# A change to a kernel

A Trainium2 kernel in raw Bass. Each change is traced through the code before it is run; then its result is given, and at the end why.

## The inputs

From the reference program:

~~~python
kernel_name = 'mk_seq_postln_d1_jaxref_r8_6734e9'
~~~

The reference program's inputs, by name, type and shape:

~~~text
L0_attn_x: float32 [8, 256, 128]
L0_attn_Wq: float32 [128, 128]
L0_attn_bq: float32 [128]
L0_attn_Wk: float32 [128, 8]
L0_attn_bk: float32 [8]
L0_attn_Wv: float32 [128, 8]
L0_attn_bv: float32 [8]
L0_attn_Wo: float32 [128, 128]
L0_attn_bo: float32 [128]
L0_ffn_g1: float32 [128]
L0_ffn_g2: float32 [128]
L0_ffn_wq: float32 [128, 1024]
L0_ffn_wk: float32 [128, 256]
L0_ffn_wv: float32 [128, 256]
L0_ffn_wo: float32 [1024, 128]
L0_ffn_router_w: float32 [128, 8]
L0_ffn_router_b: float32 [8]
L0_ffn_w1: float32 [8, 128, 256]
L0_ffn_w2: float32 [8, 128, 256]
L0_ffn_w3: float32 [8, 256, 128]
~~~

## The kernel

This version passes the check below. Parts that the changes do not touch are left out, as marked.

~~~python
from contextlib import ExitStack
import numpy as np
import concourse.bass as bass
from concourse import mybir
F32 = mybir.dt.float32
F32R = mybir.dt.float32r
BF16 = mybir.dt.bfloat16
ALU = mybir.AluOpType
ACT = mybir.ActivationFunctionType
AX = mybir.AxisListType
P = 128
NB, T, C = 8, 256, 128
NT = T // P
NTILES = NB * NT
H = 16
DA = C // H
DB = 64
HKV = 4
G = H // HKV
E, HID = 8, 256
CAP = NB * T // E
EPS_LN, EPS_RMS = 1e-5, 1e-6
NEG = -1e30
NG = 512
SLOTS = 2 * CAP
ROUTED = NTILES - NT
FINAL = [(0, ROUTED // 2), (ROUTED // 2, ROUTED), (ROUTED, NTILES)]
PARTS = [(0, ROUTED - NT), (ROUTED - NT, ROUTED), (ROUTED, NTILES)]
QA = DA * (H + 1)
QB = (H + HKV) * DB
DIAG0, OFF, DIAG1 = 0, 1, 2
BLOCKS = {DIAG0: (0, 0), OFF: (0, 1), DIAG1: (1, 1)}
CHUNKS = [(DIAG0, 0), (DIAG0, 1), (OFF, 0), (DIAG1, 0), (OFF, 1), (DIAG1, 1)]
KINDS_A = [DIAG0, OFF, DIAG1]
CHUNKS_A = [(kind, half) for kind in KINDS_A for half in range(2)]
NCH = len(CHUNKS)
ORDER = [("TA", "tv0"), ("TA", "tv1"), ("MA", "am0"), ("MA", "am1"), ("MB", "bm0"), ("MB", "bm1"),
# ... lines 38 to 47 left out
AHEAD = {"PA": 4, "MA": 3, "SA": 3, "TA": 2, "PB": 2, "MB": 1, "SB": 0, "TB": -1}
FIRST = -AHEAD["PA"]
def stages(step):
    return {x for x, a in AHEAD.items() if 0 <= step + a < NB}
# ... lines 52 to 69 left out
    def add(self, step, name):
        self.at[step, name] = len(self.at)
    def bank(self, step, name):
        return self.at[step, name] % self.banks
    def full(self, step, name):
        return self.at[step, name] + 1
    def freed(self, step, name):
        return self.at[step, name] // self.banks
RING = Ring(4)
def consts():
    pos = np.arange(T, dtype=np.float32).reshape(NT, P)
    def freq(d, n):
        return (np.float32(1.0) / np.float32(10000.0) ** (np.arange(0, d, 2, dtype=np.float32) / np.float32(d)))
# ... lines 83 to 87 left out
    ang = (pos[:, :, None] * fb[None, None, :]).astype(np.float32)
    cb = np.concatenate([np.cos(ang), np.cos(ang)], -1)
    sb = np.concatenate([-np.sin(ang), np.sin(ang)], -1)
    rot = np.concatenate([x.transpose(1, 0, 2).reshape(P, -1) for x in (ca, sa, cb, sb)], 1)
    p = np.arange(P)
    tri = (p[:, None] <= p[None, :]).astype(np.float32)
    iota = np.tile(np.arange(E, dtype=np.float32), (P, 1))
# ... lines 95 to 100 left out
    by_key = by_query.T.copy()
    top_row = np.zeros((P, P))
    top_row[0] = 1.0
    b = np.concatenate([np.eye(P), add_row, by_query, by_key, np.ones((P, P)), tri, top_row], 1)
    return f, b.astype(np.float32).astype(np.dtype("bfloat16"))
ROT = NT * DA * 2 + NT * DB * 2
CF_ID, CF_ROT, CF_IOTA, CF_DOWN, CF_ONES = 0, P, P + ROT, P + ROT + E, P + ROT + 2 * E
CF_BASE, CF_SPARE = CF_ONES + P, CF_ONES + P + 2 * E
CF = CF_SPARE + NTILES
CB_ID, CB_ADD, CB_QMASK, CB_KMASK, CB_ONES, CB_TRI, CB_TOP = (P * i for i in range(7))
CB = 7 * P
WB_IN = 16 * 8
CHAIN_A, CHAIN_B = 2 * NT + 4, 2 + 4
E_A, E_B = len(CHUNKS_A), len(CHUNKS)
RG = P // 4
NROW = 3 * DA
HA = H + 1
HK = HID // P
GT = NG // P
W_IN = 16 * 9
def build(nc, x, Wq, bq, Wk, bk, Wv, bv, Wo, bo, g1, g2, wq, wk, wv, wo, router_w, router_b,
          w1, w2, w3, cf, cb, out):
    with ExitStack() as ctx:
        inv_dram = nc.dram_tensor("inv_dram", (2 * H, P), F32, kind="Internal").ap()
        xs_dram = nc.dram_tensor("xs_dram", (E * SLOTS + NB * T, C), F32, kind="Internal").ap()
        ys_dram = nc.dram_tensor("ys_dram", (E * SLOTS, C), F32, kind="Internal").ap()
        def of_expert(dram, e):
            return dram[SLOTS * e:SLOTS * (e + 1), :].rearrange("(p j) c -> p (j c)", p=P)
        def sb(name, shape, dt=F32):
            return ctx.enter_context(nc.sbuf_tensor(name, shape, dt))
        def psum(name, shape):
            return ctx.enter_context(nc.psum_tensor(name, shape, F32))
        def sem(name):
            return ctx.enter_context(nc.semaphore(name))
        ps_st = psum("ps_st", [P, 2, 2, 512])
        ps_r = psum("ps_r", [P, RING.banks, 512])
        cft = sb("cft", [P, CF])
        cbt = sb("cbt", [P, CB], BF16)
        ident = cft[:, CF_ID:CF_ID + P]
        ones_f = cft[:, CF_ONES:CF_ONES + P]
        rot_a = cft[:, CF_ROT:CF_ROT + 2 * NT * DA].rearrange("p (k t d) -> p k t d", k=2, t=NT)
        rot_b = cft[:, CF_ROT + 2 * NT * DA:CF_ROT + ROT].rearrange("p (k t d) -> p k t d", k=2, t=NT)
        tri = cbt[:, CB_TRI:CB_TRI + P]
        iota = cft[:, CF_IOTA:CF_IOTA + E]
        down = cft[:, CF_DOWN:CF_DOWN + E]
        base = cft[:, CF_BASE:CF_BASE + 2 * E].rearrange("p (k e) -> p k e", k=2)
        spare = cft[:, CF_SPARE:CF_SPARE + NTILES]
        ident_b = cbt[:, CB_ID:CB_ID + P]
        add_row = cbt[:, CB_ADD:CB_ADD + P]
        qmask = cbt[:, CB_QMASK:CB_QMASK + P]
        kmask = cbt[:, CB_KMASK:CB_KMASK + P]
        top_row = cbt[:, CB_TOP:CB_TOP + P]
        wa = sb("wa", [P, QA + DA])
        ba = sb("ba", [P, QA + DA])
        woa = sb("woa", [P, C])
        boa = sb("boa", [P, C])
        first_row = sb("first_row", [P, P])
# ... lines 158 to 177 left out
        kdiag = [b[:, 0:4 * T].rearrange("p (j b t) -> p j b t", j=HKV // 2, b=2) for b in kbuf]
# ... lines 179 to 195 left out
        va = [sb(f"va{u}", [P, NT, RG]) for u in range(2)]
# ... lines 197 to 201 left out
        qz = flat2[:, 0:NT * H * RG].rearrange("p (t h r) -> p t h r", t=NT, h=H)
# ... lines 203 to 205 left out
        w3s = flat0[:, 0:E * HID // P * C].rearrange("p (e k c) -> p e k c", e=E, k=HID // P)
        zeros = flat1[:, 0:GT * C]
        xe, xgT, ysb = (qkr[:, :, :].rearrange("p t n -> p (t n)")[:, 2 * NG * i:2 * NG * (i + 1)]
                        .rearrange("p (a n) -> p a n", a=2) for i in range(3))
# ... lines 210 to 220 left out
            def __init__(self, name):
                self.ss, self.v, self.ln, self.r0, self.a, self.r = (
                    sb(f"{name}_{x}", [P, NT]) for x in ("ss", "v", "ln", "r0", "a", "r"))
# ... lines 224 to 245 left out
        froot = sb("froot", [P, 3, NTILES])
        oh_in, e_in, chain_r = sem("oh_in"), sem("e_in"), sem("chain_r")
        up_full = sem("up_full")
        a_in = sem("a_in")
        prod_e = sem("prod_e")
        hid_in = sem("hid_in")
        zx_in, z_dma, sc_in, sc_dma = sem("zx_in"), sem("z_dma"), sem("sc_in"), sem("sc_dma")
        xe_in = [sem("xe_in0"), sem("xe_in1")]
        ys_dma = [sem("ys_dma0"), sem("ys_dma1")]
        yg_in = [sem("yg_in0"), sem("yg_in1")]
        chain_f, fin_in = sem("chain_f"), sem("fin_in")
        inv_sb = sem("inv_sb")
        w_in = sem("w_in")
        wb_in = sem("wb_in")
        w12_in, w3_in = sem("w12_in"), sem("w3_in")
        wo_in = sem("wo_in")
        x0_in, x_in = sem("x0_in"), sem("x_in")
        prep = sem("prep")
        zeroed = sem("zeroed")
        full = sem("full")
        free = [sem(f"free{b}") for b in range(RING.banks)]
        sc_a, sc_b = sem("sc_a"), sem("sc_b")
        probs_a, probs_b = sem("probs_a"), sem("probs_b")
        xn_in = sem("xn_in")
        prod_in = sem("prod_in")
# ... lines 271 to 293 left out
        def pt_b(kind):
            return pt[:, kind % 2]
        def pt_a(kind):
            return pt[:, 2 + kind % 2]
        def counted(part):
            lo, hi = PARTS[part]
            return ps_r[:, RING.bank(NB, f"cnt{part}"), 0:2 * (hi - lo) * E] \
                .rearrange("p (k t e) -> p k t e", k=2, t=hi - lo)
        def emptied(eng, s, name):
            eng.wait_ge(free[RING.bank(s, name)], RING.freed(s, name) + 1)
        def filled(eng, s, name):
            eng.wait_ge(full, RING.full(s, name))
            return RING.bank(s, name)
        block = ctx.enter_context(nc.Block())
        @block.sync
        def _(sp):
            nc.sync.dma_start(cft[:, :], cf).then_inc(w_in, 16)
            nc.sync.dma_start(wa[:, 0:C], Wq).then_inc(w_in, 16)
            nc.sync.dma_start(wa[:, C:C + DA], Wk).then_inc(w_in, 16)
            nc.sync.dma_start(wa[:, C + DA:], Wv).then_inc(w_in, 16)
            nc.sync.dma_start(cbt[:, :], cb).then_inc(w_in, 16)
            sp.wait_ge(prep, 1)
            for i, b in enumerate((bq, bk, bv)):
                lo = [0, C, C + DA][i]
                nc.sync.dma_start(ba[0:1, lo:lo + b.shape[0]], b[None, :]).then_inc(w_in, 16)
            nc.sync.dma_start(boa[0:1, :], bo[None, :]).then_inc(w_in, 16)
            nc.sync.dma_start(woa[:, :], Wo).then_inc(wo_in, 16)
            sp.wait_ge(zx_in, 1)
            nc.sync.dma_start(xs_dram[0:E * SLOTS, :].rearrange("(e p j) c -> p e (j c)", e=E, p=P),
                              zeros.unsqueeze(1).broadcast_to([P, E, GT * C])).then_inc(z_dma, 16)
            def divisors(s):
                sp.wait_ge(inv_sb, s)
                nc.sync.dma_start(inv_dram, sums[:, :]).then_inc(i_dma, 16)
                sp.wait_ge(i_dma, 16 * s)
                for b in range(2):
                    nc.sync.dma_start(oT[DB * b:DB * (b + 1)].rearrange("p k t g c -> p (k t g c)"),
                                      inv_dram[H * b:H * (b + 1), :].rearrange("(o h) c -> o (h c)", o=1)
                                      .broadcast_to([DB, H * P])) \
                        .then_inc(b_dma, 16)
            def row_of_max_a(s, t):
                emptied(sp, s, f"nm{t}")
                rows = qta[NROW::RG, :, P * t:P * (t + 1)]
                nc.sync.dma_start(rows.bitcast(F32), nega[t][:, :].bitcast(F32)).then_inc(r_dma[t], 16)
            for s in range(FIRST, NB):
                on = stages(s)
                if s + AHEAD["TA"] == NB:
                    sp.wait_ge(x1_in, NB)
                    nc.sync.dma_start(w1s, w1.rearrange("e c h -> c e h")).then_inc(w12_in, 16)
                    nc.sync.dma_start(w2s, w2.rearrange("e c h -> c e h")).then_inc(w12_in, 16)
                if "TB" in on:
                    divisors(s)
                if "MA" in on:
                    row_of_max_a(s, 0)
                if "SB" in on:
                    emptied(sp, s, "sm1")
                    for b in range(2):
                        nc.sync.dma_start(sums[H * b:H * (b + 1), :], smb[RG * b::DB].rearrange("p t c -> p (t c)")) \
                            .then_inc(s_dma, 16)
                if "MA" in on:
                    row_of_max_a(s, 1)
                if "MB" in on:
                    emptied(sp, s, "nmT")
                    for t in range(NT):
                        nc.sync.dma_start(nrow[0:1, :, P * t:P * (t + 1)],
                                          negmax[H * t:H * (t + 1), :]).then_inc(n_dma, 16)
            sp.wait_ge(oT_in, 1 + NB - 1)
            nc.sync.dma_start(w3s, w3.rearrange("e (k p) c -> p e k c", p=P)).then_inc(w3_in, 16)
            divisors(NB)
            def load(e):
                if e < 2:
                    sp.wait_ge(sc_dma, 16 * ROUTED)
                else:
                    filled(sp, NB, f"xg{e - 2}")
                nc.sync.dma_start(xe[:, e % 2, :], of_expert(xs_dram, e)).then_inc(xe_in[e % 2], 16)
            def keep(e):
                emptied(sp, NB, f"dn{e}")
                nc.sync.dma_start(of_expert(ys_dram, e), ysb[:, e % 2, :]).then_inc(ys_dma[e % 2], 16)
            load(0)
            load(1)
            for e in range(E):
                if e + 2 < E:
                    load(e + 2)
                keep(e)
            for i, (lo, hi) in enumerate(FINAL):
                sp.wait_ge(fin_in, i + 1)
                nc.sync.dma_start(out.rearrange("b (t p) c -> p (b t) c", p=P)[:, lo:hi, :],
                                  z_all[:, lo:hi, :]).then_inc(out_dma, 16)
            sp.wait_ge(out_dma, 16 * len(FINAL))
        @block.gpsimd
        def _(pool):
            nc.gpsimd.memset(zeros, 0.0).then_inc(zx_in, 1)
            nc.gpsimd.memset(ba[:, :], 0.0)
            nc.gpsimd.memset(boa[:, :], 0.0).then_inc(prep, 1)
            nc.gpsimd.memset(first_row[:, :], 0.0).then_inc(zeroed, 1)
            nc.gpsimd.memset(oT[:, 0, 0, 0, 0:1], 0.0).then_inc(oT_in, 1)
            nc.gpsimd.memset(kz[:, :, :], 0.0).then_inc(zeroed, 1)
            for u in range(2):
                nc.gpsimd.memset(va[u][:, :, :], 0.0).then_inc(zeroed, 1)
            nc.gpsimd.memset(qz[:, :, :, :], 0.0).then_inc(prep, 1)
            pool.wait_ge(zeroed, 4)
            nc.gpsimd.memset(first_row[0:1, :], 1.0)
            nc.gpsimd.memset(kz[:, :, :].rearrange("p t (a r) -> p t a r", a=4)[:, :, :, NROW], 1.0)
            for u in range(2):
                nc.gpsimd.memset(va[u][:, :, DA:DA + 1], 1.0)
            pool.wait_ge(w_in, W_IN)
            nc.gpsimd.tensor_copy(nrow[:, :, :].rearrange("p h (t c) -> p (h t) c", t=NT),
                                  kmask.unsqueeze(1).broadcast_to([P, H * NT, P])).then_inc(prep, 1)
            for u in range(2):
                nc.gpsimd.memset(kdiag[u][:, :, :, :].bitcast(F32), 0.0).then_inc(zeroed, 1)
            def spread_a(n):
                pool.wait_ge(chain_k, n + 1)
                both = qkr_a[:, :, 0:QA].rearrange("p t (h d) -> p t h d", d=DA)
                high = hr[:, :, :].bitcast(F32).rearrange("p t (h d) -> p t h d", d=DA)
                nc.gpsimd.tensor_tensor(qz[:, :, :, 2 * DA:3 * DA], both[:, :, 0:H, :], high[:, :, 0:H, :],
                                        ALU.subtract)
                for i in range(2):
                    nc.gpsimd.tensor_copy(qz[:, :, :, DA * i:DA * (i + 1)], high[:, :, 0:H, :])
                places = kz[:, :, :].rearrange("p t (a r) -> p t a r", a=4)
                one, hi_k = (x[:, :, H:, :].broadcast_to([P, NT, 4, DA]) for x in (both, high))
                for i in (0, 2):
                    nc.gpsimd.tensor_copy(places[:, :, :, DA * i:DA * (i + 1)], hi_k)
                nc.gpsimd.tensor_tensor(places[:, :, :, DA:2 * DA], one, hi_k, ALU.subtract).then_inc(kz_in, 1)
            def add_rotary(s, t):
                for i in range(3):
                    emptied(pool, s, f"p{t}{i}")
                    w = 512 if i < 2 else HKV * DB
                    part = qkr[:, t, 512 * i:512 * i + w]
                    nc.gpsimd.tensor_tensor(part, part, prod[:, (3 * t + i) % 2, 0:w], ALU.add).then_inc(add_in, 1)
            def scatter(part):
                lo, hi = PARTS[part]
                pool.wait_ge(xfa_in, hi // NT)
                pool.wait_ge(sc_in, part + 1)
                pool.wait_ge(z_dma, 16)
                for i in range(lo, hi):
                    nc.gpsimd.indirect_dma_start(xs_dram[:, :], bass.IndirectOffsetOnAxis(sidx[:, i:i + 1], 0),
                                                 xf_all[:, i, :], None).then_inc(sc_dma, 16)
            for s in range(FIRST, NB):
                on, u, m = stages(s), s % 2, s - 1
                if "TB" in on:
                    pool.wait_ge(b_dma, 32 * s)
                    for k in range(HKV // 2):
                        ins = nc.gpsimd.tensor_tensor(
                            oT[:, k], pvb[1 - u][:, k, :, :].rearrange("p t (g c) -> p t g c", g=G), oT[:, k], ALU.mult)
                    ins.then_inc(oT_in, 1)
                if "PB" in on:
                    add_rotary(s, 0)
                    add_rotary(s, 1)
                if "PA" in on:
                    spread_a(s + AHEAD["PA"])
                if "PB" in on:
                    pool.wait_ge(add_in, 6 * (s + 2) + 6)
                    if "SB" in on:
                        pool.wait_ge(full, RING.full(s, "sm1"))
                    nc.gpsimd.tensor_copy(vb[u][:, :, :, :].rearrange("p t k d -> p t (k d)"), qkr[:, :, QB:]) \
                        .then_inc(v_in, 1)
                if "TB" in on:
                    if s == NB - 1:
                        scatter(0)
                    pool.wait_ge(xf_in, m + 1)
                    nc.gpsimd.tensor_copy(xf_all[:, NT * m:NT * (m + 1), :], xf[:, :, :]).then_inc(xfa_in, 1)
            scatter(1)
            for i in range(2):
                pool.wait_ge(ys_dma[i], 16 * (E // 2))
            for i in range(ROUTED):
                nc.gpsimd.indirect_dma_start(yg[:, i, :], None, ys_dram[:, :],
                                             bass.IndirectOffsetOnAxis(gidx[:, i:i + 1], 0)) \
                    .then_inc(yg_in[i // (ROUTED // 2)], 16)
        @block.tensor
        def _(pe):
            order = iter(RING.at)
            def fill(s, name):
                assert next(order) == (s, name)
                b, f = RING.bank(s, name), RING.freed(s, name)
                if f > 0:
                    pe.wait_ge(free[b], f)
                return ps_r[:, b, :]
            def mask_rows(s, name, i):
                o = fill(s, name)
                heads = 4 if i < 4 else 2
                o = o.rearrange("p (h k) -> p h k", h=heads)
                nc.tensor.matmul(o[:, :, P * (i >= 4):], ident_b, qmask.unsqueeze(1).broadcast_to([P, heads, P]),
                                 start=True, stop=False, skip_group_check=True)
                return o
            def turn_x(s, name, x):
                o = fill(s, name)
                for t in range(NT):
                    mm = nc.tensor.transpose(o[:, P * t:P * (t + 1)], x[:, t, :], ident)
                mm.then_inc(full, 1)
            pe.wait_ge(prep, 3)
            pe.wait_ge(wo_in, 16)
            pe.wait_ge(w_in, W_IN)
            def project_out_a(s):
                for t in range(NT):
                    o = fill(s, f"ao{t}")
                    if t == 0:
                        emptied(pe, s, "ot0")
                        emptied(pe, s, "ot1")
                    nc.tensor.matmul(o[:, 0:C], oTa[:, P * t:P * (t + 1)], woa[:, :], start=True, stop=False)
                    nc.tensor.matmul(o[:, 0:C], first_row[:, :], boa[:, :], start=False, stop=True).then_inc(full, 1)
            def scores_a(s, c):
                n = s + AHEAD["SA"]
                kind = KINDS_A[c]
# ... lines 496 to 510 left out
            def values_a(s, qt):
# ... lines 512 to 517 left out
                for i, (kind, kt) in enumerate(blocks):
                    for a in range(4):
                        mm = nc.tensor.matmul(o[RG * a:RG * (a + 1), :], va[n % 2][:, kt, :],
                                              pt_a(kind)[:, 4 * a:4 * a + 4, :], start=i == 0,
                                              stop=i == len(blocks) - 1, tile_position=(0, RG * a))
                mm.then_inc(full, 1)
            def turn_values(s):
                for t in range(NT):
                    o = fill(s, f"tv{t}")
                    if t == 0:
                        emptied(pe, s - 1, "av0")
                        emptied(pe, s - 1, "av1")
                    for b in range(4):
                        mm = nc.tensor.transpose(o[:, P * b:P * (b + 1)], pvs[:, t, P * b:P * (b + 1)], ident)
                    mm.then_inc(full, 1)
            def turn_out(s):
                for t in range(NT):
                    o = fill(s, f"ot{t}")
                    if t == 0:
                        emptied(pe, s, "tv0")
                        emptied(pe, s, "tv1")
                    nc.tensor.transpose(o[:, 0:P], oa_tok[:, t, :, :].rearrange("p h d -> p (h d)"), ident) \
                        .then_inc(full, 1)
            def project_a(s):
                o = fill(s, "qkv")
                emptied(pe, s, "ax")
                k = QA + DA
                for t in range(NT):
                    nc.tensor.matmul(o[:, k * t:k * (t + 1)], xT_a[:, P * t:P * (t + 1)], wa[:, :],
                                     start=True, stop=False)
                    mm = nc.tensor.matmul(o[:, k * t:k * (t + 1)], first_row[:, :], ba[:, :],
                                          start=False, stop=True)
                mm.then_inc(full, 1)
# ... lines 551 to 563 left out
            def maxima_a(s, lo, hi):
                if "MA" not in stages(s):
                    return
                if lo == 0:
                    for name in ("qT0", "qT1", "kT0", "kT1"):
                        emptied(pe, s - 1, name)
                for i in range(lo, hi):
                    o = mask_rows(s, f"am{i}", i)
                    q, k = (qta[:, i, 0:P], kta[:, :, 0:P]) if i < 4 else \
                        (qta[:, (i - 4) // 2, P:], kta[:, 2 * (i % 2):2 * (i % 2) + 2, :])
                    nc.tensor.matmul(o, q, k, start=False, stop=True, skip_group_check=True).then_inc(full, 1)
            def max_rows_a(s, t):
                if "MA" in stages(s):
                    o = fill(s, f"nm{t}")
                    emptied(pe, s, ("am3", "am11")[t])
                    nc.tensor.transpose(o[0:H, 0:P], rmax_a[:, H * t:H * (t + 1)], ident).then_inc(full, 1)
            def project_out(s):
                for t in range(NT):
                    o = fill(s, f"bo{t}")
                    if t == 0:
                        pe.wait_ge(oT_in, 1 + s)
                    for j in range(H // 2):
                        mm = nc.tensor.matmul(o[:, 0:C], oT[:, j % 2, t, j // 2, :], wob[:, j, :],
                                              start=j == 0, stop=j == H // 2 - 1)
                    mm.then_inc(full, 1)
            def turn_tokens(s):
                o = fill(s, "xfT")
                pe.wait_ge(xf_in, s)
                for t in range(NT):
                    mm = nc.tensor.transpose(o[:, P * t:P * (t + 1)], xf[:, t, :], ident)
                mm.then_inc(full, 1)
            def logits(s):
                o = fill(s, "lg")
                emptied(pe, s, "xfT")
                for t in range(NT):
                    nc.tensor.matmul(o[:, E * t:E * (t + 1)], xfT[:, P * t:P * (t + 1)], rw[:, :],
                                     start=True, stop=False)
                    mm = nc.tensor.matmul(o[:, E * t:E * (t + 1)], ones_f[0:1], rb[:, :], start=False, stop=True)
                mm.then_inc(full, 1)
            def counts(part):
                lo, hi = PARTS[part]
                pe.wait_ge(oh_in, part + 1)
                fill(NB, f"cnt{part}")
                o = counted(part)
                nc.tensor.matmul(o, tri, oh_b[:, :, lo:hi, :], start=True, stop=False, skip_group_check=True)
                for i in range(hi - 1):
                    first = max(lo, i + 1)
                    mm = nc.tensor.matmul(o[:, :, first - lo:, :], cbt[:, CB_ONES:CB_ONES + P],
                                          oh_b[:, :, i, :].unsqueeze(2).broadcast_to([P, 2, hi - first, E]),
                                          start=False, stop=i == hi - 2, skip_group_check=True)
                mm.then_inc(full, 1)
# ... lines 615 to 637 left out
            def maxima(s, lo, hi):
                u = s % 2
                for i in range(lo, hi) if "MB" in stages(s) else ():
# ... lines 641 to 646 left out
                    else:
                        mm = nc.tensor.matmul(o, qhi[1 - u][:, i - 4, P:], kdiag[1 - u][:, i % 2, :, :],
                                              start=False, stop=True, skip_group_check=True)
                    mm.then_inc(full, 1)
            def max_rows(s):
                o = fill(s, "nmT")
                emptied(pe, s, "bm11")
                nc.tensor.transpose(o[0:NT * H, 0:P], rmax[:, :], ident).then_inc(full, 1)
# ... lines 655 to 668 left out
            def weights(s, qt):
                if "SB" not in stages(s):
                    return
                o = fill(s, f"sm{qt}")
                blocks = [DIAG0] if qt == 0 else [OFF, DIAG1]
                for j, kind in enumerate(blocks):
                    for hk in range(HKV):
                        mm = nc.tensor.matmul(o[RG * hk:RG * (hk + 1), :], ones_f[:, 0:RG],
                                              pt_b(kind)[:, G * hk:G * (hk + 1), :], start=j == 0,
                                              stop=j == len(blocks) - 1, tile_position=(0, RG * hk))
                mm.then_inc(full, 1)
            def project(s, t):
                if t == 0:
                    emptied(pe, s, "bx")
                for i in range(3):
                    o = fill(s, f"p{t}{i}")
                    nc.tensor.matmul(o, xT_b[:, P * t:P * (t + 1)], wqkv[:, 512 * i:512 * (i + 1)],
                                     start=True, stop=True).then_inc(full, 1)
            def turn_qk(s, t):
                for i in range(3):
                    o = fill(s, f"r{t}{i}")
                    pe.wait_ge(add_in, 6 * (s + AHEAD["PB"]) + (3 * t + i + 1))
                    for j in range(4 if i < 2 else 2):
                        mm = nc.tensor.transpose(o[:, P * j:P * (j + 1)],
                                                 qkr[:, t, 512 * i + P * j:512 * i + P * (j + 1)], ident)
                    mm.then_inc(full, 1)
            def step(s):
                on = stages(s)
                if s == FIRST:
                    pe.wait_ge(x0_in, 16)
                if s == FIRST + 1:
                    pe.wait_ge(x_in, 16)
                if s + AHEAD["PB"] == 0:
                    pe.wait_ge(wb_in, WB_IN)
                if "SB" in on:
                    pe.wait_ge(n_dma, 32 * (s + 1))
                scores(s, 0)
                if "TA" in on:
                    turn_values(s)
                maxima_a(s, 0, 2)
                scores(s, 1)
                maxima(s, 0, 2)
                if "TA" in on:
                    turn_out(s)
                if "SB" in on:
# ... lines 714 to 777 left out
            def turn_slots(e):
                pe.wait_ge(xe_in[e % 2], 16 * (e // 2 + 1))
                o = fill(NB, f"xg{e}")
                for j in range(GT):
                    mm = nc.tensor.transpose(o[:, P * j:P * (j + 1)], xe[:, e % 2, C * j:C * (j + 1)], ident)
                mm.then_inc(full, 1)
            def up(e):
                emptied(pe, NB, f"xg{e}")
                for k in range(HK):
                    i = HK * e + k
                    if i > 1:
                        pe.wait_ge(prod_e, i - 1)
                    for w, ws in enumerate((w1s, w2s)):
                        mm = nc.tensor.matmul(ps_st[:, i % 2, w, :], ws[:, e, P * k:P * (k + 1)], xgT[:, e % 2, :],
                                              start=True, stop=True)
                    mm.then_inc(up_full, 1)
            def down(e):
                pe.wait_ge(hid_in, HK * (e + 1))
                o = fill(NB, f"dn{e}")
                for j in range(GT):
                    for k in range(HK):
                        mm = nc.tensor.matmul(o[:, C * j:C * (j + 1)], hid[:, e % 2, k, P * j:P * (j + 1)],
                                              w3s[:, e, k, :], start=k == 0, stop=k == HK - 1)
                mm.then_inc(full, 1)
            def up_last(e):
                i = HK * E + e
                pe.wait_ge(prod_e, i - 1)
                for w, ws in enumerate((w1s, w2s)):
                    for k in range(HK):
                        mm = nc.tensor.matmul(ps_st[:, i % 2, w, T * k:T * (k + 1)], ws[:, e, P * k:P * (k + 1)],
                                              xfT[:, :], start=True, stop=True)
                mm.then_inc(up_full, 1)
            def down_last(e):
                pe.wait_ge(hid_in, HK * E + e + 1)
                o = fill(NB, f"dl{e}")
                for t in range(NT):
                    for k in range(HK):
                        mm = nc.tensor.matmul(o[:, C * t:C * (t + 1)],
                                              hid[:, e % 2, 0, T * k + P * t:T * k + P * (t + 1)], w3s[:, e, k, :],
                                              start=k == 0, stop=k == HK - 1)
                mm.then_inc(full, 1)
# ... lines 819 to 843 left out
        def _(dve):
            def newton(root, chain, at):
                nc.vector.tensor_tensor(root.a[:, :], root.r0[:, :], root.r0[:, :], ALU.mult).then_inc(chain, 1)
                dve.wait_ge(chain, at + 1)
                nc.vector.tensor_tensor(root.a[:, :], root.a[:, :], root.v[:, :], ALU.mult).then_inc(chain, 1)
                dve.wait_ge(chain, at + 2)
                nc.vector.tensor_scalar(root.a[:, :], root.a[:, :], -0.5, 1.5, ALU.mult, ALU.add).then_inc(chain, 1)
                dve.wait_ge(chain, at + 3)
                nc.vector.tensor_tensor(root.r[:, :], root.r0[:, :], root.a[:, :], ALU.mult).then_inc(chain, 1)
                dve.wait_ge(chain, at + 4)
            def mean_square(src, root, chain, at, var):
                for t in range(NT):
                    nc.vector.tensor_tensor_reduce(junk[:, t, :], src[:, t, :], src[:, t, :], 1.0, 0.0, ALU.mult,
                                                   ALU.add, root.ss[:, t:t + 1]).then_inc(chain, 1)
                dve.wait_ge(chain, at + 2)
                nc.vector.tensor_scalar(root.v[:, :], root.ss[:, :], 1.0 / C, EPS_RMS, ALU.mult, ALU.add) \
                    .then_inc(var, 1)
            dve.wait_ge(w_in, W_IN)
            def reduce_rows(s, name, lo, hi, heads_of):
                for i in range(lo, hi):
                    b = filled(dve, s, f"{name}{i}")
                    nc.vector.tensor_reduce(heads_of(i), ps_r[:, b, :].rearrange("p (h k) -> p h k", h=4 if i < 4 else 2),
                                            AX.X, ALU.max).then_inc(free[b], 1)
            def maxima_a(s, lo, hi):
                def heads(i):
                    r = rmax_a.rearrange("p (t a b) -> p t a b", t=NT, a=4)
                    return r[:, 0, :, i] if i < 4 else r[:, 1, 2 * (i % 2):2 * (i % 2) + 2, (i - 4) // 2]
                if "MA" in stages(s):
                    reduce_rows(s, "am", lo, hi, heads)
            def maxima(s, lo, hi):
                def heads(i):
                    r = rmax.rearrange("p (t k g) -> p t k g", t=NT, k=HKV)
                    return r[:, 0, :, i] if i < 4 else r[:, 1, 2 * (i % 2):2 * (i % 2) + 2, (i - 4) // 2]
                if "MB" in stages(s):
                    reduce_rows(s, "bm", lo, hi, heads)
            def rotate_a(s):
# ... lines 880 to 883 left out
                def heads(ap, lo, hi):
                    return ap[:, :, 0:QA].rearrange("p t (h d) -> p t h d", d=DA)[:, :, :, lo:hi]
                def tab(k, lo, hi):
                    return rot_a[:, k, :, lo:hi].unsqueeze(2).broadcast_to([P, NT, HA, hi - lo])
# ... lines 888 to 892 left out
                nc.vector.tensor_tensor(heads(m2, half, DA), heads(src, 0, half), tab(1, half, DA), ALU.mult) \
                    .then_inc(prod_in, 1)
                nc.vector.tensor_copy(va[n % 2][:, :, 0:DA], src[:, :, QA:]).then_inc(free[b], 1)
                dve.wait_ge(prod_in, n + 1)
                nc.vector.tensor_tensor(qkr_a[:, :, 0:QA], m1, m2, ALU.add).then_inc(rot_in, 1)
                dve.wait_ge(rot_in, n + 1)
                nc.vector.tensor_copy(hr[:, :, :], qkr_a[:, :, 0:QA]).then_inc(chain_k, 1)
            def normalise_a(s):
                m = s + AHEAD["TA"]
                for t in range(NT):
                    b = filled(dve, s, f"tv{t}")
                    o = ps_r[:, b, :].rearrange("p (h r) -> p h r", r=RG)
                    nc.vector.reciprocal(rda[:, t, :], o[:, :, DA]).then_inc(chain_o, 1)
                    dve.wait_ge(chain_o, 2 * m + (t + 1))
                    nc.vector.tensor_tensor(oa_tok[:, t, :, :], o[:, :, 0:DA],
                                            rda[:, t, :].unsqueeze(2).broadcast_to([P, H, DA]),
                                            ALU.mult).then_inc(free[b], 1)
# ... lines 910 to 928 left out
            def layernorm_a(s):
                m = s + AHEAD["TA"]
                dve.wait_ge(r0_a, m + 1)
                newton(root_a, chain_a, CHAIN_A * m + 2 * NT)
                for t in range(NT):
                    ins = nc.vector.tensor_scalar(x1_all[:, NT * m + t, :], y_a[:, t, :], mv[:, t, 0:1],
                                                  root_a.r[:, t:t + 1], ALU.subtract, ALU.mult)
                ins.then_inc(x1_in, 1)
                dve.wait_ge(x1_in, m + 1)
# ... lines 938 to 948 left out
                    def heads(ap, lo, hi):
                        return ap.rearrange("p (h d) -> p h d", h=nh)[:, :, lo:hi]
                    def tab(k, lo, hi):
                        return rot_b[:, k, t, lo:hi].unsqueeze(1).broadcast_to([P, nh, hi - lo])
# ... lines 953 to 960 left out
            def split(s, t):
                u, n = s % 2, s + AHEAD["PB"]
                for i in range(3):
# ... lines 964 to 970 left out
                    else:
                        for k in range(2):
                            half = slice(DB * k, DB * (k + 1))
                            ins = nc.vector.tensor_tensor(klo[u][half, :, cols], src[half, 0:2],
                                                          kdiag[u][half, :, k, cols].bitcast(F32), ALU.subtract)
                    ins.then_inc(free[b], 1)
            def invert(s):
                dve.wait_ge(s_dma, 32 * s)
                nc.vector.reciprocal(sums[:, :], sums[:, :]).then_inc(inv_sb, 1)
            def step(s):
                on, n, m = stages(s), s + AHEAD["PB"], s - 1
                if n == 0:
                    dve.wait_ge(wb_in, WB_IN)
                if "TB" in on:
                    invert(s)
                if "TA" in on:
                    normalise_a(s)
                maxima_a(s, 0, 2)
                maxima(s, 0, 2)
                if s == NB - 1:
                    first_choices(0)
                maxima_a(s, 2, 4)
                if "TA" in on:
                    residual_a(s)
                maxima(s, 2, 4)
                if "TA" in on:
# ... lines 997 to 1042 left out
            def link(ins):
                at[0] += 1
                ins.then_inc(chain_r, 1)
                dve.wait_ge(chain_r, at[0])
            TT, V = nc.vector.tensor_tensor, nc.vector
            def scale_values(s, u):
                dve.wait_ge(b_dma, 32 * s)
                for k in range(HKV // 2):
                    ins = TT(oT[:, k], pvb[u][:, k, :, :].rearrange("p t (g c) -> p t g c", g=G), oT[:, k], ALU.mult)
                ins.then_inc(oT_in, 1)
            def residual(s, m):
                for t in range(NT):
                    b = filled(dve, s, f"bo{t}")
                    TT(y[:, t, :], ps_r[:, b, 0:C], x1_all[:, NT * m + t, :], ALU.add).then_inc(free[b], 1)
                for t in range(NT):
                    emptied(dve, s, f"bo{t}")
                TT(z_all[:, NT * m:NT * (m + 1), :], x1_all[:, NT * m:NT * (m + 1), :], y[:, :, :], ALU.add) \
                    .then_inc(z_in, 1)
            def take_logits(s, m):
                b = filled(dve, s, "lg")
                V.tensor_copy(lg_all[:, NT * m:NT * (m + 1), :],
                              ps_r[:, b, 0:NT * E].rearrange("p (t e) -> p t e", t=NT)).then_inc(free[b], 1)
# ... lines 1065 to 1124 left out
            def newton_root(v, a, r):
                I32 = mybir.dt.int32
                link(V.tensor_scalar(a.bitcast(I32), v.bitcast(I32), 1, None, ALU.logical_shift_right))
                link(V.tensor_scalar(r.bitcast(I32), a.bitcast(I32), -1, 0x5f3759df, ALU.mult, ALU.add))
                for _ in range(3):
                    link(TT(a, r, r, ALU.mult))
                    link(TT(a, a, v, ALU.mult))
                    link(V.tensor_scalar(a, a, -0.5, 1.5, ALU.mult, ALU.add))
                    link(TT(r, r, a, ALU.mult))
            def take_slots(e):
                b = filled(dve, NB, f"xg{e}")
                if e > 1:
                    dve.wait_ge(up_full, HK * (e - 1))
                V.tensor_copy(xgT[:, e % 2, :], ps_r[:, b, :]).then_inc(free[b], 1)
            def gate(i):
                if i == 0:
                    filled(dve, NB - 1, "sm1")
                dve.wait_ge(a_in, i + 1)
                TT(gated[:, i % 2, :], asb[:, i % 2, :], ps_st[:, i % 2, 1, :], ALU.mult).then_inc(prod_e, 1)
            def take_outputs(e):
                b = filled(dve, NB, f"dn{e}")
                if e > 1:
                    dve.wait_ge(ys_dma[e % 2], 16 * (e // 2))
                V.tensor_copy(ysb[:, e % 2, :], ps_r[:, b, :]).then_inc(free[b], 1)
            def keep_inputs(lo, hi, src):
                for i in range(lo, hi):
                    ins = V.scalar_tensor_tensor(z_all[:, i, :], src[:, i - lo, :], wx[:, i:i + 1], z_all[:, i, :],
                                                 ALU.mult, ALU.add)
                link(ins)
            def add_last(e):
                b = filled(dve, NB, f"dl{e}")
                if e:
                    emptied(dve, NB, f"dl{e - 1}")
                for t in range(NT):
                    i = ROUTED + t
                    ins = V.scalar_tensor_tensor(z_all[:, i, :], ps_r[:, b, C * t:C * (t + 1)], we[:, t, e:e + 1],
                                                 z_all[:, i, :], ALU.mult, ALU.add)
                ins.then_inc(free[b], 1)
# ... lines 1163 to 1220 left out
            gate(HK * E)
            take_outputs(E - 1)
            for e in range(E):
                if e + 1 < E:
                    gate(HK * E + e + 1)
                add_last(e)
            emptied(dve, NB, f"dl{E - 1}")
            for part in range(3):
                layernorm(part)
        @block.scalar
        def _(act):
            nc.scalar.dma_start(x_all[:, 0:NT, :], x[0].rearrange("(t p) c -> p t c", p=P)).then_inc(x0_in, 16)
            nc.scalar.dma_start(x_all[:, NT:, :], x[1:].rearrange("b (t p) c -> p (b t) c", p=P)).then_inc(x_in, 16)
            for to, of in ((wqkv[:, 0:H * DB], wq), (wqkv[:, H * DB:QB], wk), (wqkv[:, QB:], wv),
                           (rw[:, :], router_w), (rb[:, :], router_b[None, :]),
                           (g1b[:, :], g1[None, :].broadcast_to([P, C])),
                           (g2b[:, :], g2[None, :].broadcast_to([P, C])),
                           (wob[:, :, :], wo.rearrange("(j p) c -> p j c", p=P))):
                nc.scalar.dma_start(to, of).then_inc(wb_in, 16)
            nc.scalar.preload_act_table_set("natural_log_exp_and_others")
            def exp_a(s, c):
                n = s + AHEAD["SA"]
                kind, half = CHUNKS_A[c]
                act.wait_ge(sc_a, n * E_A + c + 1)
                nc.scalar.activation(pt_a(kind)[:, 8 * half:8 * half + 8, :],
                                     ps_st[:, c % 2, :, :].rearrange("p b (h t) -> p (b h) t", h=4),
                                     ACT.Exp, scale=DA ** -0.5).then_inc(probs_a, 1)
            def exp(s, c):
                if "SB" in stages(s):
                    kind, half = CHUNKS[c]
                    act.wait_ge(sc_b, s * E_B + c + 1)
                    nc.scalar.activation(pt_b(kind)[:, 8 * half:8 * half + 8, :],
                                         ps_st[:, c % 2, :, :].rearrange("p b (h t) -> p (b h) t", h=4),
                                         ACT.Exp, scale=DB ** -0.5).then_inc(probs_b, 1)
            def neg_max(s):
                b = filled(act, s, "nmT")
                if s + 1:
                    act.wait_ge(n_dma, 32 * (s + 1))
                nc.scalar.activation(negmax[:, :], ps_r[0:NT * H, b, 0:P], ACT.Copy, scale=-1.0) \
                    .then_inc(free[b], 1)
            def turned_x(s, name, xT):
                b = filled(act, s, name)
                nc.scalar.activation(xT[:, :], ps_r[:, b, 0:T], ACT.Copy).then_inc(free[b], 1)
            def inverse_root(root, var, ln, r0, count):
                act.wait_ge(var, count)
                nc.scalar.activation(root.ln[:, :], root.v[:, :], ACT.Ln).then_inc(ln, 1)
                act.wait_ge(ln, count)
                nc.scalar.activation(root.r0[:, :], root.ln[:, :], ACT.Exp, scale=-0.5).then_inc(r0, 1)
            def turned_a(s, name, to):
                for t in range(NT):
                    b = filled(act, s, f"{name}{t}")
                    nc.scalar.activation(to[:, :, P * t:P * (t + 1)], ps_r[:, b, :].rearrange("p (b t) -> p b t", b=4),
                                         ACT.Copy).then_inc(free[b], 1)
            def neg_max_a(s, t):
                if "MA" in stages(s):
                    n = s + AHEAD["MA"]
                    b = filled(act, s, f"nm{t}")
                    if n:
                        act.wait_ge(r_dma[t], 16 * n)
                    nc.scalar.activation(nega[t][:, :], ps_r[0:H, b, 0:P], ACT.Copy, scale=-1.0).then_inc(free[b], 1)
            def take_values_a(s, qt):
                b = filled(act, s, f"av{qt}")
                nc.scalar.activation(pvs[:, qt, :], ps_r[:, b, :], ACT.Copy).then_inc(free[b], 1)
            def take_turned(s):
                for t in range(NT):
                    b = filled(act, s, f"ot{t}")
                    nc.scalar.activation(oTa[:, P * t:P * (t + 1)], ps_r[:, b, 0:P], ACT.Copy).then_inc(free[b], 1)
            def take_values(s, i):
                if "SB" in stages(s):
                    b = filled(act, s, f"bv{i}")
                    if i == 0 and s > 1:
                        act.wait_ge(oT_in, 1 + s - 1)
                    nc.scalar.activation(pvb[s % 2][:, i % 2, i // 2, :], ps_r[:, b, :], ACT.Copy).then_inc(free[b], 1)
            def take_weights(s, qt):
                if "SB" in stages(s):
                    b = filled(act, s, f"sm{qt}")
                    if qt == 0 and s:
                        act.wait_ge(s_dma, 32 * s)
                    nc.scalar.activation(smb[:, qt, :], ps_r[:, b, :], ACT.Copy).then_inc(free[b], 1)
            def high_parts(s, t):
# ... lines 1301 to 1312 left out
            def turned_tokens(s):
                b = filled(act, s, "xfT")
                nc.scalar.activation(xfT[:, :], ps_r[:, b, 0:T], ACT.Copy).then_inc(free[b], 1)
            def step(s):
                on, n, m = stages(s), s + AHEAD["PB"], s - 1
                if n == 0:
                    act.wait_ge(zeroed, 6)
                if s == 0:
                    act.wait_ge(z_dma, 16)
                exp(s, 0)
                exp(s, 1)
# ... lines 1324 to 1372 left out
            def weigh(part):
                lo, hi = PARTS[part]
                act.wait_ge(oh_in, part + 1)
                nc.scalar.activation(ru[:, 2, lo:hi], ru[:, 1, lo:hi], ACT.Exp).then_inc(e_in, 1)
            for s in range(FIRST, NB):
                step(s)
            def copy(i):
                act.wait_ge(up_full, i + 1)
                if i > 1:
                    act.wait_ge(prod_e, i - 1)
                nc.scalar.activation(asb[:, i % 2, :], ps_st[:, i % 2, 0, :], ACT.Copy).then_inc(a_in, 1)
            def gelu(i):
                act.wait_ge(prod_e, i + 1)
                e, k = (i // HK, i % HK) if i < HK * E else (i - HK * E + E, 0)
                if k == 0 and e > 1:
                    filled(act, NB, f"dn{e - 2}" if e < E + 2 else f"dl{e - 2 - E}")
                nc.scalar.activation(hid[:, e % 2, k, :], gated[:, i % 2, :], ACT.Gelu).then_inc(hid_in, 1)
# ... lines 1390 to 1403 left out
_NAMES = ["L0_attn_x", "L0_attn_Wq", "L0_attn_bq", "L0_attn_Wk", "L0_attn_bk", "L0_attn_Wv", "L0_attn_bv",
          "L0_attn_Wo", "L0_attn_bo", "L0_ffn_g1", "L0_ffn_g2", "L0_ffn_wq", "L0_ffn_wk", "L0_ffn_wv",
          "L0_ffn_wo", "L0_ffn_router_w", "L0_ffn_router_b", "L0_ffn_w1", "L0_ffn_w2", "L0_ffn_w3"]
def kernel(**inputs):
# ... lines 1408 to 1411 left out
    cf, cb = consts()
    for name, a in [(n, inputs[n]) for n in _NAMES] + [("table_f32", cf), ("table_bf16", cb)]:
        a = np.ascontiguousarray(a)
        arrays[f"in_{name}"] = a
        args.append(nc.dram_tensor(f"in_{name}", a.shape, mybir.dt.from_np(a.dtype), kind="ExternalInput").ap())
    args.append(nc.dram_tensor("out_0", (NB, T, C), F32, kind="ExternalOutput").ap())
# ... lines 1418 to 1421 left out
~~~

## The check

Each version is built for the chip and then run in the instruction-level simulator with its race detector on. The run must end, and the outputs must be finite and agree with the reference within bounds. A version can fail by a data race, a semaphore race, a deadlock, NaN or inf, wrong values, a read of memory that it has not written, or a refusal by the build. The simulator fills memory that was never written with NaN and refuses most reads of bytes that still belong to an earlier tile. The race detector takes semaphore waits and drains, with what follows from them, as order. Queue order serves between TensorE's matmuls and transposes, except in the row-tile case below; on another engine it does not order a compute instruction's write after an earlier compute instruction's read, whatever the distance. It also counts as data races, when nothing orders them, two engines on one PSUM bank and 32-partition quadrant, reads included; two matmuls from different row tiles of one tiling mode into one bank and quadrant; and two Pool instructions in which different Q7 cores both read or both write the same 16 partitions, the cores being counted from each operand's start partition. A wait on an engine's compute instruction covers its earlier compute instructions. Most reads of SBUF or PSUM bytes last written under another tensor's name are refused, padding included.

## Change 1, to the kernel above

~~~diff
--- before.py
+++ after.py
@@ -117,7 +117,8 @@
 HA = H + 1
 HK = HID // P
 GT = NG // P
-W_IN = 16 * 9
+W_IN, C_IN = 16 * 8, 16 * 2
+CF_FIRST = CF_ROT + 2 * NT * DA
 def build(nc, x, Wq, bq, Wk, bk, Wv, bv, Wo, bo, g1, g2, wq, wk, wv, wo, router_w, router_b,
           w1, w2, w3, cf, cb, out):
     with ExitStack() as ctx:
@@ -255,7 +256,7 @@
         yg_in = [sem("yg_in0"), sem("yg_in1")]
         chain_f, fin_in = sem("chain_f"), sem("fin_in")
         inv_sb = sem("inv_sb")
-        w_in = sem("w_in")
+        w_in, c_in = sem("w_in"), sem("c_in")
         wb_in = sem("wb_in")
         w12_in, w3_in = sem("w12_in"), sem("w3_in")
         wo_in = sem("wo_in")
@@ -307,17 +308,19 @@
         block = ctx.enter_context(nc.Block())
         @block.sync
         def _(sp):
-            nc.sync.dma_start(cft[:, :], cf).then_inc(w_in, 16)
+            nc.sync.dma_start(cft[:, 0:CF_FIRST], cf[:, 0:CF_FIRST]).then_inc(w_in, 16)
             nc.sync.dma_start(wa[:, 0:C], Wq).then_inc(w_in, 16)
             nc.sync.dma_start(wa[:, C:C + DA], Wk).then_inc(w_in, 16)
             nc.sync.dma_start(wa[:, C + DA:], Wv).then_inc(w_in, 16)
-            nc.sync.dma_start(cbt[:, :], cb).then_inc(w_in, 16)
             sp.wait_ge(prep, 1)
             for i, b in enumerate((bq, bk, bv)):
                 lo = [0, C, C + DA][i]
                 nc.sync.dma_start(ba[0:1, lo:lo + b.shape[0]], b[None, :]).then_inc(w_in, 16)
             nc.sync.dma_start(boa[0:1, :], bo[None, :]).then_inc(w_in, 16)
+            nc.sync.dma_start(cbt[:, :], cb).then_inc(c_in, 16)
+            nc.sync.dma_start(cft[:, CF_FIRST:], cf[:, CF_FIRST:]).then_inc(c_in, 16)
             nc.sync.dma_start(woa[:, :], Wo).then_inc(wo_in, 16)
+            sp.wait_ge(wb_in, WB_IN)
             sp.wait_ge(zx_in, 1)
             nc.sync.dma_start(xs_dram[0:E * SLOTS, :].rearrange("(e p j) c -> p e (j c)", e=E, p=P),
                               zeros.unsqueeze(1).broadcast_to([P, E, GT * C])).then_inc(z_dma, 16)
@@ -381,7 +384,6 @@
             sp.wait_ge(out_dma, 16 * len(FINAL))
         @block.gpsimd
         def _(pool):
-            nc.gpsimd.memset(zeros, 0.0).then_inc(zx_in, 1)
             nc.gpsimd.memset(ba[:, :], 0.0)
             nc.gpsimd.memset(boa[:, :], 0.0).then_inc(prep, 1)
             nc.gpsimd.memset(first_row[:, :], 0.0).then_inc(zeroed, 1)
@@ -389,17 +391,16 @@
             nc.gpsimd.memset(kz[:, :, :], 0.0).then_inc(zeroed, 1)
             for u in range(2):
                 nc.gpsimd.memset(va[u][:, :, :], 0.0).then_inc(zeroed, 1)
-            nc.gpsimd.memset(qz[:, :, :, :], 0.0).then_inc(prep, 1)
+            nc.gpsimd.memset(qz[:, :, :, :], 0.0)
             pool.wait_ge(zeroed, 4)
             nc.gpsimd.memset(first_row[0:1, :], 1.0)
             nc.gpsimd.memset(kz[:, :, :].rearrange("p t (a r) -> p t a r", a=4)[:, :, :, NROW], 1.0)
             for u in range(2):
-                nc.gpsimd.memset(va[u][:, :, DA:DA + 1], 1.0)
-            pool.wait_ge(w_in, W_IN)
+                ins = nc.gpsimd.memset(va[u][:, :, DA:DA + 1], 1.0)
+            ins.then_inc(prep, 1)
+            pool.wait_ge(c_in, C_IN)
             nc.gpsimd.tensor_copy(nrow[:, :, :].rearrange("p h (t c) -> p (h t) c", t=NT),
                                   kmask.unsqueeze(1).broadcast_to([P, H * NT, P])).then_inc(prep, 1)
-            for u in range(2):
-                nc.gpsimd.memset(kdiag[u][:, :, :, :].bitcast(F32), 0.0).then_inc(zeroed, 1)
             def spread_a(n):
                 pool.wait_ge(chain_k, n + 1)
                 both = qkr_a[:, :, 0:QA].rearrange("p t (h d) -> p t h d", d=DA)
@@ -440,6 +441,10 @@
                     add_rotary(s, 1)
                 if "PA" in on:
                     spread_a(s + AHEAD["PA"])
+                if s == FIRST:
+                    for z in range(2):
+                        nc.gpsimd.memset(kdiag[z][:, :, :, :].bitcast(F32), 0.0).then_inc(zeroed, 1)
+                    nc.gpsimd.memset(zeros, 0.0).then_inc(zx_in, 1)
                 if "PB" in on:
                     pool.wait_ge(add_in, 6 * (s + 2) + 6)
                     if "SB" in on:
@@ -479,8 +484,7 @@
                 for t in range(NT):
                     mm = nc.tensor.transpose(o[:, P * t:P * (t + 1)], x[:, t, :], ident)
                 mm.then_inc(full, 1)
-            pe.wait_ge(prep, 3)
-            pe.wait_ge(wo_in, 16)
+            pe.wait_ge(prep, 2)
             pe.wait_ge(w_in, W_IN)
             def project_out_a(s):
                 for t in range(NT):
@@ -698,6 +702,9 @@
                     pe.wait_ge(x0_in, 16)
                 if s == FIRST + 1:
                     pe.wait_ge(x_in, 16)
+                    pe.wait_ge(c_in, C_IN)
+                    pe.wait_ge(wo_in, 16)
+                    pe.wait_ge(prep, 3)
                 if s + AHEAD["PB"] == 0:
                     pe.wait_ge(wb_in, WB_IN)
                 if "SB" in on:
@@ -981,6 +988,7 @@
                 on, n, m = stages(s), s + AHEAD["PB"], s - 1
                 if n == 0:
                     dve.wait_ge(wb_in, WB_IN)
+                    dve.wait_ge(c_in, C_IN)
                 if "TB" in on:
                     invert(s)
                 if "TA" in on:
@@ -1230,6 +1238,8 @@
         @block.scalar
         def _(act):
             nc.scalar.dma_start(x_all[:, 0:NT, :], x[0].rearrange("(t p) c -> p t c", p=P)).then_inc(x0_in, 16)
+            nc.scalar.preload_act_table_set("natural_log_exp_and_others")
+            act.wait_ge(w_in, W_IN)
             nc.scalar.dma_start(x_all[:, NT:, :], x[1:].rearrange("b (t p) c -> p (b t) c", p=P)).then_inc(x_in, 16)
             for to, of in ((wqkv[:, 0:H * DB], wq), (wqkv[:, H * DB:QB], wk), (wqkv[:, QB:], wv),
                            (rw[:, :], router_w), (rb[:, :], router_b[None, :]),
@@ -1237,7 +1247,6 @@
                            (g2b[:, :], g2[None, :].broadcast_to([P, C])),
                            (wob[:, :, :], wo.rearrange("(j p) c -> p j c", p=P))):
                 nc.scalar.dma_start(to, of).then_inc(wb_in, 16)
-            nc.scalar.preload_act_table_set("natural_log_exp_and_others")
             def exp_a(s, c):
                 n = s + AHEAD["SA"]
                 kind, half = CHUNKS_A[c]
~~~

### Trace

1. The diff, hunk by hunk.
 - Constants: `W_IN` goes from 16 * 9 to 16 * 8, `C_IN = 16 * 2` is new, and `CF_FIRST = CF_ROT + 2 * NT * DA`.
 - A new semaphore `c_in`.
 - Sync: `cft` is loaded in two column ranges. `cbt` moves after the biases, and it and the tail of `cft` count on `c_in`. A wait on `wb_in` comes before the store of `zeros`.
 - Pool head: the memset of `zeros` leaves. The `prep` increment moves from `qz` to the last `va` ones memset. The wait on `w_in` becomes one on `c_in`. The `kdiag` memsets leave.
 - Pool loop: at `s == FIRST`, after `spread_a`, the `kdiag` memsets (`zeroed`) and the `zeros` memset (`zx_in`) appear.
 - TensorE head: `prep` 3 becomes 2, and `wo_in` is dropped.
 - TensorE at `FIRST + 1`: waits on `c_in`, `wo_in` and `prep` 3.
 - VectorE: a wait on `c_in` at `n == 0`.
 - ScalarE: the table preload comes earlier, and there is a wait on `w_in` before the rest of `x` and the weights are loaded.

2. Counts. `w_in` gets the first `cft` part, `Wq`, `Wk`, `Wv`, `bq`, `bk`, `bv`, `bo`: 8 DMAs, 128 = `W_IN`. `c_in` gets `cbt` and the `cft` tail: 32 = `C_IN`. `wb_in` gets eight DMAs, 128 = `WB_IN`. Every wait on these is for the full total, so no partial count from overlapping DMAs can meet one.

3. The column split. `CF_FIRST` = 128 + 2*2*8 = 160. Columns 0 to 160 hold `ident` (0:128) and `rot_a` (128:160). `rot_b` starts at `CF_ROT + 2 * NT * DA` = 160, so the cut falls exactly between tables. `iota`, `down`, `ones_f`, `base` and `spare` are in the tail. Both DMAs write under the name `cft`.

4. Does any engine read the tail, or `cbt`, before `c_in` is waited for? With `AHEAD`, step -4 holds PA only, -3 adds MA and SA, -2 adds TA and PB, -1 adds MB, 0 adds SB.
 - TensorE at -4: `turn_x` uses `ident`; `project_a` uses `xT_a`, `wa`, `first_row`, `ba`. None is in the second group. `mask_rows` reads `ident_b` and `qmask` first at MA, step -3, below the new `pe.wait_ge(c_in, C_IN)` at the top of that step. `ones_f` in `weights` and `logits`, and `tri` in `counts`, come later still.
 - VectorE: `rotate_a` reads `rot_a` (first part, `w_in`). `rot_b` is read from PB, n = 0, s = -2, after the new wait. The `iota` family belongs to the choice code, from s = 7.
 - Pool: `kmask` is read after `pool.wait_ge(c_in, C_IN)`.
 The bodies of `turn_qk_a` and `scores_a` are left out. The names "qT"/"kT" emptied at `s - 1` by `maxima_a` put `turn_qk_a` in step -4, and its operands cannot be checked here. No printed line shows a bf16 table in it.

5. `prep` and the Pool head. Increments in order: `boa` (1), second `va` ones memset (2), `nrow` copy (3). Sync's wait for 1 still covers both bias zeroings, since `ba` precedes `boa`. TensorE's wait for 2 covers everything Pool issued up to the ones in `va`: `first_row` with its row of ones, `kz` with its `NROW` column, and the `qz` zeroing. All printed PA operands are therefore ordered before the first matmul. `first_row` was formerly covered by 3; 2 now sits after it. Inside the head, `pool.wait_ge(zeroed, 4)` follows increments from `first_row`, `kz` and two `va`, four exactly; the `kdiag` increments 5 and 6 come later.

6. Is the `qz` zeroing still ordered before `spread_a` writes `qz`, although its own increment is gone? The chain is memset, `prep` 2, TensorE's `project_a`, `full`, VectorE's `rotate_a`, `chain_k` 1, then `pool.wait_ge(chain_k, n + 1)`. The wait for 2 covers the earlier memset, so the two writes stay ordered.

7. `nrow`. The copy is Pool's third `prep`. The Sync writes of `nrow[0:1]` start at MB, s = -1, behind `emptied(sp, s, "nmT")`: ScalarE's release of a bank filled by TensorE, which passed `prep` 3 at step -3. That is ordered, two steps ahead.

8. `kdiag` moved. ScalarE waits `zeroed` 6 at n = 0, s = -2; Pool issues both memsets at s = -4. VectorE's `split` reads `kdiag` in PB only: the banks `r{t}{i}` are filled after `add_in`, which Pool increments at -2, behind the memsets in its own stream. Could an earlier user of `kbuf` now be overwritten? Formerly the memset came after the `w_in` wait with no order against anything but these readers, so a writer of those bytes before -2 would already have raced. The loop variable is `z`, so `u` keeps `s % 2`.

9. `zeros` moved. It lies in `flat1`, whose owner is in a left-out line. Chain: memset, `zx_in` 1, Sync's DMA, `z_dma` 16, ScalarE's wait at s = 0 and Pool's wait in `scatter`. In the passing version these waits end that DMA's read of `zeros`, so an engine's write of the bytes before ScalarE's step 0 would likely race there. The window -4 to 0 is therefore likely free, and a memset at the end of step -4 by the same engine fits in it.

10. Deadlock? Sync blocks on `wb_in`, then `zx_in`. `wb_in` needs ScalarE past `w_in`; all eight `w_in` DMAs, and those of `c_in` and `wo_in`, are issued above Sync's wait and need only `prep` 1 from Pool's head. `zx_in` needs `spread_a(0)`: `chain_k` 1, so `rotate_a`, so `project_a`, so `prep` 2, `w_in`, `x0_in` and ScalarE's copy of "ax". `x0_in` is issued before ScalarE's new wait. Pool's wait on `c_in` precedes `spread_a` and does not depend on Sync's blocked part. Sync's first loop duty is `row_of_max_a` at -3, so its late start holds back nothing that `zx_in` needs. TensorE at -3 waits for `c_in`, `wo_in` and `prep` 3, all reachable. No cycle.

11. Dropped waits and neighbours. `woa` is first read in `project_out_a`, a TA job at -2, after `wo_in` at -3. `x_all[:, NT:]` lands later but is still guarded by `x_in` at -3. The later weights are guarded by `wb_in` at n = 0 on TensorE and VectorE. The preload before the wait changes no data. The moved Pool memsets touch SBUF only and use views already accepted; the DMA slices keep matching shapes, [P, 160] against [P, 160] and the remainder likewise.

12. Weighing. No count is off, each moved write still precedes its readers through a wait, and no cycle appears. The riskiest new access is the later load of `cbt` and the `cft` tail against TensorE's first reads; it closes at `pe.wait_ge(c_in, C_IN)` in step `FIRST + 1`, with the unseen `turn_qk_a` as the residual doubt. The forecast is a pass.

Verdict before the run: it passes the check (chance of passing: 88 in 100).

### Result

The version passed the check. It also gave the right result on a Trainium2 chip.

## Why change 1 passed

A near version failed with a data race:

~~~text
RaceCondition: Single-core race (core 0)
READ(first_row) without proper synchronization with prior op WRITE(first_row) which is Pool instruction #13, but this READ is only synchronized with Pool instructions through #12.
Prior Instruction I-242 :  PL Memset wait:S[zeroed]>=4 out=[dt.float32@first_row_set:[[128, 1], [1, 128]]] mode=Const constant=1065353216 
Current Instruction I-561 :  PE Matmult out=[dt.float32@ps_r_set+512:[[2048, 128], [1, 144]]] in=[dt.float32@ba_set:[[144, 128], [1, 144]], dt.float32@first_row_set:[[128, 128], [1, 128]]] start_tensor_calc=False stop_tensor_calc=True tile_size=(128, 128) tile_position=(0, 0) 
~~~

From that version to this one:

~~~diff
--- before.py
+++ after.py
@@ -392,10 +392,11 @@
             for u in range(2):
                 nc.gpsimd.memset(va[u][:, :, :], 0.0).then_inc(zeroed, 1)
-            nc.gpsimd.memset(qz[:, :, :, :], 0.0).then_inc(prep, 1)
+            nc.gpsimd.memset(qz[:, :, :, :], 0.0)
             pool.wait_ge(zeroed, 4)
             nc.gpsimd.memset(first_row[0:1, :], 1.0)
             nc.gpsimd.memset(kz[:, :, :].rearrange("p t (a r) -> p t a r", a=4)[:, :, :, NROW], 1.0)
             for u in range(2):
-                nc.gpsimd.memset(va[u][:, :, DA:DA + 1], 1.0)
+                ins = nc.gpsimd.memset(va[u][:, :, DA:DA + 1], 1.0)
+            ins.then_inc(prep, 1)
             pool.wait_ge(c_in, C_IN)
             nc.gpsimd.tensor_copy(nrow[:, :, :].rearrange("p h (t c) -> p (h t) c", t=NT),
~~~

The weakest place is TensorE's head, where `pe.wait_ge(prep, 3)` became `pe.wait_ge(prep, 2)`. The third increment comes from the `nrow` copy, which now follows `pool.wait_ge(c_in, C_IN)`; waiting for 2 lets TensorE start before it. The order then rests on which Pool instruction makes the second increment.

In the near version that was `nc.gpsimd.memset(qz[:, :, :, :], 0.0).then_inc(prep, 1)`, which stands before `nc.gpsimd.memset(first_row[0:1, :], 1.0)`. The message says so: the read of `first_row` by I-561, whose other operand is `ba_set`, so a bias matmul, likely that of `project_a`, is synchronized with Pool only through #12, while I-242, the write of the ones, is Pool instruction #13. #12 is thus the `qz` memset, which the code issues directly before that write; the wait on `zeroed` between them is shown by the message as part of I-242.

This version moves the increment to `ins.then_inc(prep, 1)` after the last ones memset of `va`. A wait on an engine's compute instruction covers its earlier compute instructions (the check's rule), so 2 covers `first_row`, the `NROW` places of `kz` and `va`. In the passing kernel before the change, `prep` 3 on the later `nrow` copy gave that cover.

In the printed lines the later tables are kept right by `pe.wait_ge(c_in, C_IN)` at `FIRST + 1` for TensorE, by `dve.wait_ge(c_in, C_IN)` at `n == 0` for VectorE, and by `pool.wait_ge(c_in, C_IN)` before the `nrow` copy for Pool.

The trace in hindsight. The forecast was right. Step 5 decided it: `prep` 2 sits after the ones in `first_row`, and the near version's race shows what that placement prevents. The counts of step 2 hold: 8 DMAs give 128, two give 32, eight give 128. In step 3, 128 + 2*2*8 = 160 holds. Step 6's chain and step 10's acyclic order agree with the printed lines. Step 8 is false where it says that the old `kdiag` memsets had no order against anything but their readers: they stood before `spread_a(0)`, whose last instruction increments `kz_in`, so any instruction behind a wait on `kz_in` also came after them, and the new place gives that order up for `kz_in` 1. Step 4 rested on `turn_qk_a`, left out, and steps 8 and 9 reason about bytes of `kbuf` and `flat1` from the passing version rather than from printed lines. The pass settles these doubts in the simulator, and the stated right result on the chip agrees.

To carry over. When a wait is lowered to an earlier count so that an engine can start sooner, find the compute instruction that makes that increment and check that every write the engine will read behind that wait alone, with no later wait to cover it, is issued at or before it, later partial writes such as a row of ones included.
